# A change to a kernel

A Trainium2 kernel in raw Bass. Each change is traced through the code before it is run; then its result is given, and at the end why.

## The inputs

From the reference program:

~~~python
kernel_name = 'mk_gnn_resnorm_d2_gnn_r8_6d0a05'
~~~

The reference program's inputs, by name, type and shape:

~~~text
x: float32 [50000, 16]
src: int32 [850000]
dst: int32 [850000]
edge_type_6: int32 [850000]
edge_type_8: int32 [850000]
L0_gnn_W: float32 [5, 8, 8]
L0_gnn_Bv: float32 [5, 8]
L1_gnn_W1: float32 [8, 16, 16]
L1_gnn_root1: float32 [16, 16]
L1_gnn_b1: float32 [16]
L1_gnn_W2: float32 [8, 16, 16]
L1_gnn_root2: float32 [16, 16]
L1_gnn_b2: float32 [16]
~~~

## The kernel

This version passes the check below. Parts that the changes do not touch are left out, as marked.

~~~python
import concourse.bass as bass
from concourse import mybir
from contextlib import ExitStack
F32 = mybir.dt.float32
BF16 = mybir.dt.bfloat16
U16 = mybir.dt.uint16
I16 = mybir.dt.int16
I32 = mybir.dt.int32
ALU = mybir.AluOpType
ACT = mybir.ActivationFunctionType
AX = mybir.AxisListType
P = 128
FEAT = 16
NODES1 = 50000
EDGES = 850000
CH = 8
NODES0 = NODES1 // CH
ROW0 = CH * FEAT
TYPES0 = 5
RELS = 8
EPS = 1e-5
TILES = 6656
LISTS = P
PER = TILES // LISTS
COLS = PER * P
LAST_VALID = EDGES - (LISTS - 1) * COLS
FULL_TILES = EDGES // P
WINS = -(-NODES1 // P)
STEPS = 7040
SPAN_BITS = 6
SPAN = 1 << SPAN_BITS
SPANS = STEPS // SPAN
GROUP = 8
GROUPS = STEPS // GROUP
RING = 13
RTILES = RING * SPAN
TURNS = TILES // RTILES
HOLD = -(-(WINS - 1 + SPAN - 1) // SPAN)
ACC_WINS = 400
WINS0 = -(-NODES0 // P)
TAIL0 = NODES0 - (WINS0 - 1) * P
SPAN0 = 32
RING0 = 4
RTILES0 = RING0 * SPAN0
BLOCKS0 = TILES // SPAN0
PER_ROUND = 8
TILE_ROUNDS = BLOCKS0 // PER_ROUND
ROUNDS = -(-(FULL_TILES + WINS0) // (SPAN0 * PER_ROUND))
GATES = 220
PARTS = 4
TPW = 7
SETS = WINS0 // TPW
CHUNK = TPW * CH
assert TILES == TURNS * RTILES and TILES * P >= EDGES and STEPS >= FULL_TILES + WINS
assert STEPS - (WINS - 1) <= TILES and ACC_WINS >= WINS - 1 + GROUP and WINS0 == SETS * TPW
assert ROUNDS * PER_ROUND <= GATES and HOLD + 1 < RING and RING0 >= 3
class Steps:
    def __init__(self, eng, sem, done=0):
        self.eng, self.sem, self.n, self.done = eng, sem, 0, done
    def __call__(self, ins):
        ins.then_inc(self.sem, 1)
        self.n += 1
    def wait(self):
        self.eng.wait_ge(self.sem, self.done + self.n)
class Scope:
    def __init__(self, nc, ctx, prefix):
        self.nc, self.ctx, self.prefix = nc, ctx, prefix
        self.sems = []
        ctx.callback(self.clear)
    def clear(self):
        if self.sems:
            self.nc.clear_and_free_semaphores(self.sems)
            self.nc.all_engine_barrier()
    def sb(self, name, shape, dt=F32):
        return self.ctx.enter_context(self.nc.sbuf_tensor(f"{self.prefix}_{name}", shape, dt))
    def ps(self, name, shape):
        return self.ctx.enter_context(self.nc.psum_tensor(f"{self.prefix}_{name}", shape, F32))
    def sem(self, name):
        self.sems.append(self.nc.alloc_semaphore(name=f"{self.prefix}_{name}"))
        return self.sems[-1]
    def block(self):
        return self.ctx.enter_context(self.nc.Block())
def fetch(pool, out, table, idx, count, landed):
    for j in range(count):
        pool.indirect_dma_start(out=out[:, j, :], out_offset=None, in_=table,
                                in_offset=bass.IndirectOffsetOnAxis(ap=idx[:, j:j + 1], axis=0)).then_inc(landed, 16)
def load_x(eng, env, x_sb, landed):
    eng.dma_start(x_sb[:, 0:WINS0 - 1, :], env.x[0:(WINS0 - 1) * P * CH, :]
                  .rearrange("(t n o) b -> n t (o b)", n=P, o=CH)).then_inc(landed, 16)
    eng.dma_start(x_sb[0:TAIL0, WINS0 - 1, :], env.x[(WINS0 - 1) * P * CH:NODES1, :]
                  .rearrange("(n o) b -> n (o b)", o=CH)).then_inc(landed, 16)
LIST_PARTS = ((0, 112), (112, 127))
def load_list(eng, to, frm, landed):
    for a, z in LIST_PARTS:
        eng.dma_start(to[a:z, :], frm[a * COLS:z * COLS].rearrange("(p c) -> p c", c=COLS)).then_inc(landed, 16)
    eng.dma_start(to[LISTS - 1:LISTS, 0:LAST_VALID],
                  frm[(LISTS - 1) * COLS:EDGES].rearrange("(p c) -> p c", p=1)).then_inc(landed, 16)
def stage_edges(nc, env):
    width = TYPES0 * ROW0
    with ExitStack() as ctx:
        s = Scope(nc, ctx, "ed")
        src = s.sb("src", [P, COLS], I32)
        typ6 = s.sb("typ6", [P, COLS], I32)
        typ8 = s.sb("typ8", [P, COLS], I32)
        flat = s.sb("flat", [P, COLS])
        x_sb = s.sb("x_sb", [P, WINS0, ROW0])
# ... lines 107 to 135 left out
        got = s.sb("got", [P, SPAN // PARTS, P], I32)
        pad = s.sb("pad", [16, (TILES * P - EDGES) // 16], I32)
        turn_ps = [s.ps(f"turn_ps{b}", [P, 512]) for b in range(2)]
        mul_ps = s.ps("mul_ps", [P, 2, 512])
        bend_ps = s.ps("bend_ps", [P, 512])
        wide_ps = [s.ps(f"wide_ps{b}", [P, 4, P]) for b in range(2)]
        small_in, x_in, last_in, src_in, type6_in, type8_in, dst_stored, padded, iotas = map(s.sem, (
            "small_in", "x_in", "last_in", "src_in", "type6_in", "type8_in", "dst_stored", "padded", "iotas"))
        mix_ready, staged, turned, back, multiplied, read_out, step = map(s.sem, (
            "mix_ready", "staged", "turned", "back", "multiplied", "read_out", "step"))
        below_ready, bend_ready, steps_ready, tables_ready, tables_out, tables_back = map(s.sem, (
            "below_ready", "bend_ready", "steps_ready", "tables_ready", "tables_out", "tables_back"))
        got_in, got_ready, got_turned, got_used = [s.sem(f"got_in{b}") for b in range(PARTS)], s.sem("got_ready"), s.sem(
            "got_turned"), s.sem("got_used")
        idx0_ready, idx1_ready, wide_turned, wide_read, idx_out = map(s.sem, (
            "idx0_ready", "idx1_ready", "wide_turned", "wide_read", "idx_out"))
        stored = [s.sem(f"stored{b}") for b in range(2)]
        block = s.block()
        table0 = env.table0.rearrange("(n r) f -> n (r f)", n=NODES0)
        batches = PER // 4
        half, part = SPAN // 2, SPAN // PARTS
        @block.sync
        def _(sp):
            sp.wait_ge(padded, 1)
            strided = env.dst[0:FULL_TILES * P].rearrange("(t q) -> t q", q=P)[:, P - 1:P]
            for a, z in LIST_PARTS:
                sp.dma_start(last_i[a:z, :], strided[a * PER:z * PER, :].rearrange("(p k) q -> p (k q)", k=PER)
                             ).then_inc(last_in, 16)
            left = FULL_TILES - (LISTS - 1) * PER
            sp.dma_start(last_i[LISTS - 1:LISTS, 0:left], strided[(LISTS - 1) * PER:, :].rearrange(
                "(p k) q -> p (k q)", k=left)).then_inc(last_in, 16)
            sp.wait_ge(padded, 2)
            load_x(sp, env, x_sb, x_in)
            sp.dma_start(env.dst_d[0:EDGES].rearrange("(a b) -> a b", a=2000),
                         env.dst.rearrange("(a b) -> a b", a=2000)).then_inc(dst_stored, 16)
            sp.dma_start(env.dst_d[EDGES:].rearrange("(a b) -> a b", a=16), pad[:, :]).then_inc(dst_stored, 16)
            sp.dma_start(env.gate_t[0:1, 0:BLOCKS0], env.dst[0:(BLOCKS0 - 1) * SPAN0 * P + 1]
                         [0::SPAN0 * P].rearrange("(a k) -> a k", a=1)).then_inc(dst_stored, 16)
            sp.wait_ge(padded, 5)
            load_list(sp, src, env.src, src_in)
            load_list(sp, typ6, env.type6, type6_in)
            load_list(sp, typ8, env.type8, type8_in)
            for t in range(WINS0):
                rows = TAIL0 if t == WINS0 - 1 else P
                sp.wait_ge(read_out, t + 1)
                sp.dma_start(table0[t * P:t * P + rows, :], out[0:rows, t % 2, :]).then_inc(stored[t % 2], 16)
            sp.wait_ge(tables_ready, 1)
            for to, frm in ((env.step_d, step_v), (env.step0_d, step_v0)):
                sp.dma_start(to.rearrange("(p j) -> p j", j=SPAN), frm[0:SPANS, :]).then_inc(tables_out, 16)
            for to, frm in ((env.first_d, first_w), (env.first0_d, first_w0)):
                sp.dma_start(to.rearrange("(p j) -> p j", j=SPAN // GROUP), frm[0:SPANS, :]).then_inc(tables_out, 16)
            sp.dma_start(env.gate_d.rearrange("(p j) -> p j", j=2), gate_w[0:SPANS, :]).then_inc(tables_out, 16)
            sp.dma_start(env.need_d.rearrange("(p j) -> p j", j=1), need[0:SPANS, :]).then_inc(tables_out, 16)
            sp.wait_ge(tables_out, 96)
            for to, frm in ((env.steps, env.step_d), (env.steps0, env.step0_d), (env.firsts, env.first_d),
                            (env.firsts0, env.first0_d), (env.gate_w, env.gate_d), (env.needs, env.need_d)):
                sp.dma_start(to[:, :], frm.rearrange("(a k) -> a k", a=1)).then_inc(tables_back, 16)
            sp.wait_ge(wide_read, batches)
            sp.dma_start(env.idx0_d, typ6[:, :]).then_inc(idx_out, 16)
            sp.wait_ge(wide_read, 2 * batches)
            sp.dma_start(env.idx1_d, typ8[:, :]).then_inc(idx_out, 16)
            sp.wait_ge(idx_out, 32)
            sp.wait_ge(tables_back, 96)
            sp.wait_ge(dst_stored, 48)
            for b in range(2):
                sp.wait_ge(stored[b], 16 * ((WINS0 + 1 - b) // 2))
        @block.gpsimd
        def _(pool):
            nc.gpsimd.iota(win_id[:, :], pattern=[[1, WINS]], base=0, channel_multiplier=0,
                           allow_small_or_imprecise_dtypes=True).then_inc(iotas, 1)
            nc.gpsimd.iota(step_id[:, :], pattern=[[1, SPAN]], base=0, channel_multiplier=SPAN,
                           allow_small_or_imprecise_dtypes=True).then_inc(iotas, 1)
            nc.gpsimd.iota(env.lane_id[:, :], pattern=[[1, P]], base=0, channel_multiplier=0,
                           allow_small_or_imprecise_dtypes=True).then_inc(iotas, 1)
            nc.gpsimd.iota(env.rel_id[:, :], pattern=[[1, RELS]], base=0, channel_multiplier=0,
                           allow_small_or_imprecise_dtypes=True).then_inc(iotas, 1)
            pool.wait_ge(steps_ready, 1)
            pool.wait_ge(dst_stored, 48)
            rows = env.dst_d.rearrange("(t q) -> t q", q=P)
            for b in range(PARTS):
                if b:
                    pool.wait_ge(got_turned, b * part // 4)
                fetch(pool, got[0:SPANS], rows, step_i[0:SPANS, b * part:(b + 1) * part], part, got_in[b])
        @block.scalar
        def _(act):
            for i in range(CH):
                act.dma_start(rep[i * FEAT:(i + 1) * FEAT, :],
                              env.w0[i:i + 1, :].to_broadcast([FEAT, TYPES0 * CH])).then_inc(small_in, 16)
            act.dma_start(bias_in[:, :], env.b0.rearrange("(a t) o -> a (t o)", a=1)).then_inc(small_in, 16)
            act.dma_start(env.ident[:, :], env.eye).then_inc(small_in, 16)
            act.wait_ge(x_in, 32)
            def stage(t):
                if t > 1:
                    act.wait_ge(turned, t - 1)
                nc.scalar.copy(xt[:, t % 2, :], x_sb[:, t, :]).then_inc(staged, 1)
            stage(0)
            for t in range(WINS0):
                if t + 1 < WINS0:
                    stage(t + 1)
                act.wait_ge(turned, t + 1)
                if t > 1:
                    act.wait_ge(multiplied, t - 1)
                nc.scalar.copy(x_turned[:, t % 2, :], turn_ps[t % 2][:, 0:P]).then_inc(back, 1)
                act.wait_ge(multiplied, t + 1)
                if t > 1:
                    act.wait_ge(stored[t % 2], 16 * (t // 2))
                nc.scalar.copy(out[:, t % 2, 0:512], mul_ps[:, 0, :])
                nc.scalar.copy(out[:, t % 2, 512:width], mul_ps[:, 1, 0:width - 512]).then_inc(read_out, 1)
            def turned_lists(to, done):
                view = to[:, :].rearrange("q (p k) -> q k p", k=PER)
                for n in range(batches):
                    act.wait_ge(wide_turned, done + n + 1)
                    nc.scalar.copy(view[:, 4 * n:4 * n + 4, :], wide_ps[n % 2][:, :, :]).then_inc(wide_read, 1)
            act.wait_ge(idx0_ready, 1)
            turned_lists(typ6, 0)
            by_step = env.local[:, :].rearrange("e (p j) -> e j p", j=SPAN)
            for n in range(SPAN // 4):
                act.wait_ge(got_turned, n + 1)
                nc.scalar.copy(by_step[:, 4 * n:4 * n + 4, :], turn_ps[n % 2][:, :].rearrange(
                    "e (j p) -> e j p", j=4)[:, :, 0:SPANS]).then_inc(got_used, 1)
            act.wait_ge(idx1_ready, 1)
            turned_lists(typ8, batches)
        @block.tensor
        def _(pe):
            pe.wait_ge(small_in, 16 * (CH + 2))
            pe.wait_ge(below_ready, 1)
            nc.tensor.matmul(bend_ps[:, 0:WINS], ones[:, :], below[:, :], start=True, stop=True
                             ).then_inc(bend_ready, 1)
            pe.wait_ge(mix_ready, 1)
            def turn(t):
                pe.wait_ge(staged, t + 1)
                if t > 1:
                    pe.wait_ge(back, t - 1)
                nc.tensor.transpose(turn_ps[t % 2][:, 0:P], xt[:, t % 2, :], env.ident[:, :]).then_inc(turned, 1)
            turn(0)
            for t in range(WINS0):
                if t + 1 < WINS0:
                    turn(t + 1)
                pe.wait_ge(back, t + 1)
                if t:
                    pe.wait_ge(read_out, t)
                for k, (a, z) in enumerate(((0, 512), (512, width))):
                    nc.tensor.matmul(mul_ps[:, k, 0:z - a], x_turned[:, t % 2, :], mix[:, a:z], start=True, stop=False)
                    last = nc.tensor.matmul(mul_ps[:, k, 0:z - a], one_row[:, :], bias_row[:, a:z],
                                            start=False, stop=True)
                last.then_inc(multiplied, 1)
            def turn_lists(ready, done):
                pe.wait_ge(ready, 1)
                for n in range(batches):
                    if done + n > 1:
                        pe.wait_ge(wide_read, done + n - 1)
                    for j in range(4):
                        k = 4 * n + j
                        last = nc.tensor.transpose(wide_ps[n % 2][:, j, :], flat[:, k * P:(k + 1) * P], env.ident[:, :])
                    last.then_inc(wide_turned, 1)
            turn_lists(idx0_ready, 0)
            pe.wait_ge(back, WINS0)
            for n in range(SPAN // 4):
                if n % (part // 4) == 0:
                    pe.wait_ge(got_ready, n // (part // 4) + 1)
                if n > 1:
                    pe.wait_ge(got_used, n - 1)
                for j in range(4):
                    k = (4 * n + j) % part
                    last = nc.tensor.transpose(turn_ps[n % 2][:, j * P:j * P + SPANS],
                                               got[0:SPANS, k, :].bitcast(F32), env.ident[0:SPANS, 0:SPANS])
                last.then_inc(got_turned, 1)
            turn_lists(idx1_ready, batches)
        @block.vector
        def _(dve):
            st = Steps(dve, step)
            nc.vector.memset(last_i[:, :], NODES1).then_inc(padded, 1)
            nc.vector.memset(x_sb[:, WINS0 - 1, :], 0.0)
            nc.vector.memset(pad[:, :], NODES1)
            nc.vector.memset(env.gate_t[:, :], NODES1).then_inc(padded, 1)
            nc.vector.memset(src[:, LAST_VALID:], 0).then_inc(padded, 1)
            nc.vector.memset(typ6[:, LAST_VALID:], 0).then_inc(padded, 1)
            nc.vector.memset(typ8[:, LAST_VALID:], 0).then_inc(padded, 1)
            nc.vector.memset(one_row[:, :], 1.0)
            st(nc.vector.memset(ones[:, :], 1.0))
# ... lines 316 to 322 left out
            for a, z in ((0, 256), (256, WINS)):
# ... lines 324 to 329 left out
                st.wait()
            dve.sem_inc(below_ready, 1)
            dve.wait_ge(small_in, 16 * (CH + 2))
            st(nc.vector.tensor_reduce(lane[:, :], env.ident[:, :].rearrange("p (o b) -> p b o", b=FEAT),
# ... lines 334 to 340 left out
            st.wait()
            dve.sem_inc(mix_ready, 1)
            dve.wait_ge(bend_ready, 1)
            st(nc.vector.tensor_tensor(bend[:, :], bend_ps[:, 0:WINS], win_id[:, :], ALU.add))
            st.wait()
            lasts = WINS - 1
            for b in range(2):
                view = cmp[:, 0:half * lasts].rearrange("p (j w) -> p j w", w=lasts)
                st(nc.vector.tensor_tensor(view, bend[:, 0:lasts].unsqueeze(1).to_broadcast([P, half, lasts]),
                                           step_id[:, b * half:(b + 1) * half].unsqueeze(2)
                                           .to_broadcast([P, half, lasts]), ALU.is_lt))
                st.wait()
                st(nc.vector.tensor_reduce(step_w[:, b * half:(b + 1) * half], view, AX.X, ALU.add))
                st.wait()
            st(nc.vector.tensor_tensor(step_t[:, :], step_id[:, :], step_w[:, :], ALU.subtract))
            st.wait()
            st(nc.vector.tensor_copy(step_i[:, :], step_t[:, :]))
            st.wait()
            dve.sem_inc(steps_ready, 1)
            grouped = step_w[:, :].rearrange("p (g j) -> p g j", j=GROUP)
            st(nc.vector.tensor_tensor(step_c[:, :].rearrange("p (g j) -> p g j", j=GROUP), grouped,
# ... lines 362 to 409 left out
def stage_sum0(nc, env):
    with ExitStack() as ctx:
        s = Scope(nc, ctx, "s0")
        rows = s.sb("rows", [P, RTILES0, ROW0])
        idx = s.sb("idx", [P, RING0, SPAN0], I32)
# ... lines 415 to 418 left out
        start, free, hot_ready, multiplied, added = map(s.sem, ("start", "free", "hot_ready", "multiplied", "added"))
        idx_in = [s.sem(f"idx_in{b}") for b in range(RING0)]
        landed = [s.sem(f"landed{b}") for b in range(RING0)]
# ... lines 422 to 425 left out
            def load(k):
                return eng.value_load(gate[0:1, bass.ds(k, 1)])
# ... lines 428 to 435 left out
        def _(sp):
            def body(b, turn, k):
                sp.wait_ge(free, k + 1)
                sp.dma_start(idx[:, b, :], env.idx0_d[:, bass.ds(k * SPAN0, SPAN0)]).then_inc(idx_in[b], 16)
            each_block(sp, env.gate_t, NODES0, TILE_ROUNDS, body)
        @block.gpsimd
        def _(pool):
            pool.wait_ge(start, 1)
            def body(b, turn, k):
                pool.wait_ge(idx_in[b], (turn + 1) * 16)
                pool.sem_inc(claimed, 1)
                fetch(pool, rows[:, b * SPAN0:(b + 1) * SPAN0], env.table0, idx[:, b], SPAN0, landed[b])
            each_block(pool, env.gate_t, NODES0, TILE_ROUNDS, body)
        @block.tensor
        def _(pe):
            pe.wait_ge(start, 1)
            pe.sem_inc(free, 2)
            def body(b, turn, k):
                with pe.If(pe.value_load(env.gate_t[0:1, bass.ds(k, 1)]) < NODES0):
                    pe.wait_ge(landed[b], (turn + 1) * (16 * SPAN0))
                for g in range(per):
                    _, where = nc.values_load_multi_w_load_instructions(
                        env.steps0[0:1, bass.ds(k * SPAN0 + g * GROUP, GROUP)], engines=[pe.engine],
                        min_val=0, max_val=RTILES0 * GROUP - 1)
                    pe.wait_ge(hot_ready, k * per + g + 1)
                    pe.wait_ge(added, k * per + g + 1)
                    for c in range(2):
                        nc.tensor.matmul(ps[g % 2][:, c * 512:(c + 1) * 512], zero[:, 0:P], zero[:, :],
                                         start=True, stop=False, skip_group_check=True)
                    for j, v in enumerate(where):
                        last = nc.tensor.matmul(ps[g % 2][:, bass.ds((v % GROUP) * ROW0, ROW0)], hot[:, g % 2, j, :],
                                                rows[:, bass.ds(v // GROUP, 1), :].rearrange("e a f -> e (a f)"),
                                                start=False, stop=True, skip_group_check=True)
                    last.then_inc(multiplied, 1)
                pe.sem_inc(free, 1)
            each_block(pe, env.gate_w, WINS0, ROUNDS, body)
        @block.vector
        def _(dve):
            nc.vector.memset(zero[:, :], 0.0)
            nc.vector.memset(env.acc0[:, :, :], 0.0)
            nc.vector.tensor_copy(iota_ps[:, 0:P], env.lane_id[:, :])
            nc.vector.memset(rows[:, :, :], 0.0).then_inc(start, 1)
            dve.wait_ge(start, 1)
            dve.sem_inc(added, 2)
            def body(b, turn, k):
                def add(g):
                    first = dve.value_load(env.firsts0[0:1, bass.ds(k * per + g, 1)], min_val=0, max_val=WINS0)
                    at = env.acc0[:, bass.ds(first, GROUP), :]
                    dve.wait_ge(multiplied, k * per + g + 1)
                    dve.wait_ge(added, k * per + g + 2)
                    nc.vector.tensor_tensor(at, at, ps[g % 2][:, :].rearrange("n (w f) -> n w f", f=ROW0),
                                            ALU.add).then_inc(added, 1)
                for g in range(per):
                    if g > 1:
                        add(g - 2)
                    local = env.local[:, bass.ds(k * SPAN0 + g * GROUP, GROUP)]
                    nc.vector.tensor_tensor(hot[:, g % 2, :, :], iota_ps[:, 0:P].unsqueeze(1).to_broadcast(
                        [P, GROUP, P]), local.unsqueeze(2).to_broadcast([P, GROUP, P]), ALU.is_equal
                        ).then_inc(hot_ready, 1)
                add(per - 2)
                add(per - 1)
            each_block(dve, env.gate_w, WINS0, ROUNDS, body)
# ... lines 498 to 516 left out
class Table:
    def __init__(self, nc, env, s, values, weights, table, root_d, root_sb, by_window):
        self.nc, self.env, self.values = nc, env, values
        self.root_d, self.root_sb, self.by_window = root_d, root_sb, by_window
# ... lines 521 to 536 left out
    def load_weights(self, eng):
        for i in range(CH):
            eng.dma_start(self.rep[i * FEAT:(i + 1) * FEAT, 0:RELS * FEAT].rearrange("b (r c) -> b r c", c=FEAT),
                          self.w.rearrange("r b c -> b r c")).then_inc(self.weights_in, 16)
            eng.dma_start(self.rep[i * FEAT:(i + 1) * FEAT, RELS * FEAT:], self.root).then_inc(self.weights_in, 16)
    def make_mix(self, dve):
        nc, st = self.nc, Steps(dve, self.mix_step)
# ... lines 544 to 555 left out
    def pe(self, pe):
        nc = self.nc
        pe.wait_ge(self.mix_ready, 1)
        def turn(t):
            pe.wait_ge(self.staged, t + 1)
            if t > 1:
                pe.wait_ge(self.back, t - 1)
            nc.tensor.transpose(self.turn_ps[t % 2][:, 0:P], self.xt[:, t % 2, :],
                                self.env.ident[:, :]).then_inc(self.turned, 1)
# ... lines 565 to 579 left out
        def stage(t):
            if t > 1:
                act.wait_ge(self.turned, t - 1)
            nc.scalar.copy(self.xt[:, t % 2, :], self.values[:, t, :]).then_inc(self.staged, 1)
        def turn_back(t):
            act.wait_ge(self.turned, t + 1)
            if t > 1:
                act.wait_ge(self.multiplied, t - 1)
            nc.scalar.copy(self.x_turned[:, t % 2, :], self.turn_ps[t % 2][:, 0:P]).then_inc(self.back, 1)
# ... lines 589 to 600 left out
    def dve(self, dve):
        nc = self.nc
        for t in range(WINS0):
            dve.wait_ge(self.multiplied, t + 1)
            if t > 1:
                dve.wait_ge(self.stored[t % 2], (t // 2) * self.per_tile())
            nc.vector.tensor_copy(self.out[:, t % 2, 512:1024], self.mul_ps[t % 2][:, 1, :])
            to = self.out[:, t % 2, 1024:] if self.root_d is not None else self.root_sb[:, t, :]
            nc.vector.tensor_copy(to, self.mul_ps[t % 2][:, 2, 0:ROW0]).then_inc(self.read_rest, 1)
    def per_tile(self):
        return 16 if self.root_d is None else 32
    def sp(self, sp):
        for t in range(WINS0):
            rows = TAIL0 if t == WINS0 - 1 and not self.by_window else P
            sp.wait_ge(self.read_out, t + 1)
            sp.wait_ge(self.read_rest, t + 1)
            at = slice(t * P * CH, t * P * CH + rows * CH)
            pattern = "(o n) c -> n o c" if self.by_window else "(n o) c -> n o c"
            sp.dma_start(self.flat[at, :].rearrange(pattern, o=CH), self.out[0:rows, t % 2, 0:self.width]
                         .rearrange("n (o c) -> n o c", o=CH)).then_inc(self.stored[t % 2], 16)
            if self.root_d is not None:
                at = slice(t * P * CH, (t + 1) * P * CH)
                sp.dma_start(self.root_d[at, :].rearrange("(n o) c -> n (o c)", o=CH),
                             self.out[:, t % 2, self.width:]).then_inc(self.stored[t % 2], 16)
        for b in range(2):
            sp.wait_ge(self.stored[b], self.per_tile() * ((WINS0 + 1 - b) // 2))
def stage_x1(nc, env, weights, table):
    slots = WINS0 * CH
    with ExitStack() as ctx:
# ... lines 630 to 638 left out
        def _(sp):
            sp.wait_ge(zeroed, 1)
            load_x(sp, env, x_sb, loaded)
            tb.load_weights(sp)
            sp.wait_ge(x1_ready, 1)
            sp.dma_start(env.x1_d.rearrange("(t n o) b -> n t (o b)", n=P, o=CH), x_sb[:, :, :]).then_inc(x1_stored, 16)
            tb.sp(sp)
            sp.wait_ge(x1_stored, 16)
        @block.scalar
        def _(act):
            act.wait_ge(var_ready, 1)
            nc.scalar.activation(var[:, :], var[:, :], ACT.Sqrt).then_inc(rooted, 1)
            tb.act(act)
        @block.tensor
        def _(pe):
            tb.pe(pe)
        @block.vector
        def _(dve):
            st = Steps(dve, step)
            nc.vector.memset(x_sb[:, WINS0 - 1, :], 0.0).then_inc(zeroed, 1)
            tb.make_mix(dve)
            dve.wait_ge(loaded, 32)
            layer0 = env.acc0[:, 0:WINS0, :]
            st(nc.vector.tensor_tensor(x_sb[:, :, :], x_sb[:, :, :], layer0, ALU.add))
            st.wait()
            def root():
                dve.sem_inc(var_ready, 1)
                dve.wait_ge(rooted, 1)
            layer_norm(nc, st, x_sb[:, :, :].rearrange("p t (o b) -> p (t o) b", b=FEAT),
                       layer0.rearrange("p t (o b) -> p (t o) b", b=FEAT), mean[:, :], var[:, :], slots, root)
            dve.sem_inc(x1_ready, 1)
            dve.sem_inc(tb.values_ready, 1)
            tb.dve(dve)
class Norm:
    def __init__(self, nc, env, s, ps):
        self.nc, self.env = nc, env
# ... lines 675 to 683 left out
        small = ps[:, 3584:4096]
        self.ends_ps = small[0:RELS, 0:2 * P].rearrange("r (j p) -> r j p", j=2)
        self.start_ps = small[:, 2 * P:2 * P + 2 * RELS].rearrange("p (j r) -> p j r", j=2)
        self.wide_ps = small[:, 0:2 * P].rearrange("p (j q) -> p j q", j=2)
        self.turn_ps = [ps[:, b * 512:(b + 1) * 512].rearrange("q (k p) -> q k p", k=4) for b in (5, 6)]
        self.before = s.sb("before", [P, 1], I32)
        self.after = s.sb("after", [P, 1], I32)
# ... lines 691 to 694 left out
        self.back_row = s.sb("back_row", [P, P])
        self.ends = s.sb("ends", [P, 2, RELS])
        self.carry_in = s.sb("carry_in", [RELS, 2, P])
        self.carry_row = s.sb("carry_row", [RELS, 2, P])
        self.start_row = s.sb("start_row", [RELS, 2, P])
        self.start = s.sb("start", [P, 2, RELS])
        (self.padded, self.type_in, self.dst_in, self.summed, self.wide_ready, self.wide_turned, self.turned,
         self.rows_ready, self.returned, self.step, self.norm_ready, self.list_turned, self.list_read) = map(s.sem, (
             "padded", "type_in", "dst_in", "summed", "wide_ready", "wide_turned", "turned", "rows_ready", "returned",
             "nstep", "norm_ready", "list_turned", "list_read"))
        self.batches = PER // 4
    def sp(self, sp):
        env = self.env
        sp.wait_ge(self.padded, 1)
        sp.dma_start(self.count[:, :].bitcast(I32), env.dst_d.rearrange("(p c) -> p c", c=COLS)
                     ).then_inc(self.dst_in, 16)
        sp.dma_start(self.before[1:P, :], env.dst_d[0:(P - 1) * COLS].rearrange("(p c) -> p c", c=COLS)
                     [:, COLS - 1:COLS]).then_inc(self.dst_in, 16)
        sp.dma_start(self.after[0:P - 1, :], env.dst_d[COLS:P * COLS].rearrange("(p c) -> p c", c=COLS)
                     [:, 0:1]).then_inc(self.dst_in, 16)
        load_list(sp, self.norm[:, :].bitcast(I32), env.type8, self.type_in)
    def pe(self, pe):
# ... lines 717 to 724 left out
        for j in range(2):
            nc.tensor.transpose(self.start_ps[:, j, :], self.start_row[:, j, :],
                                ident[0:RELS, 0:RELS]).then_inc(self.returned, 1)
        pe.wait_ge(self.norm_ready, 1)
        for n in range(self.batches):
# ... lines 730 to 735 left out
    def act(self, act):
        view = self.env.big0[:, :].rearrange("q (p k) -> q k p", k=PER)
        for n in range(self.batches):
            act.wait_ge(self.list_turned, n + 1)
            self.nc.scalar.copy(view[:, 4 * n:4 * n + 4, :], self.turn_ps[n % 2]).then_inc(self.list_read, 1)
    def dve(self, dve):
        nc, env = self.nc, self.env
        st = Steps(dve, self.step)
        nc.vector.memset(self.before[:, :], -1)
        nc.vector.memset(self.after[:, :], NODES1 + 1)
        nc.vector.memset(self.norm[:, :].bitcast(I32)[:, LAST_VALID:], 0).then_inc(self.padded, 1)
        dst = self.count[:, :].bitcast(I32)
# ... lines 748 to 763 left out
        for seg, col in ((self.in_first, first), (self.in_last, last)):
            st(nc.vector.tensor_scalar(seg, dst, col, -float(2 * RELS), ALU.is_equal, ALU.mult))
        st.wait()
        dve.sem_inc(self.wide_ready, 1)
        dve.wait_ge(self.type_in, 48)
        st(nc.vector.tensor_copy(self.rel, typ))
# ... lines 770 to 772 left out
        st.wait()
        for r in range(RELS):
            for j, seg in enumerate((self.in_first, self.in_last)):
                st(nc.vector.tensor_scalar(self.junk, seg, float(r - 2 * RELS), 0.0, ALU.is_equal, ALU.add,
                                           accum_out=self.ends[:, j, r:r + 1]))
                st.wait()
# ... lines 779 to 784 left out
        st.wait()
        dve.sem_inc(self.summed, 1)
        dve.wait_ge(self.turned, 2)
        cont = self.cont_row[0:RELS, 1:P]
        st(nc.vector.tensor_tensor(self.carry_in[:, 0, 1:P], cont, self.ends_ps[:, 1, 0:P - 1], ALU.mult))
        st(nc.vector.tensor_tensor(self.carry_in[:, 1, 0:P - 1], cont, self.ends_ps[:, 0, 1:P], ALU.mult))
        st.wait()
        st(nc.vector.tensor_tensor_scan(self.carry_row[:, 0, :], self.pass_row[0:RELS, :], self.carry_in[:, 0, :], 0.0,
                                        ALU.mult, ALU.add))
        st(nc.vector.tensor_tensor_scan(self.carry_row[:, 1, ::-1], self.back_row[0:RELS, ::-1],
                                        self.carry_in[:, 1, ::-1], 0.0, ALU.mult, ALU.add))
        st.wait()
        st(nc.vector.tensor_copy(self.start_row[:, 0, :], self.carry_row[:, 0, :]))
        st(nc.vector.tensor_tensor(self.start_row[:, 1, 0:P - 1], self.carry_row[:, 0, 1:P],
                                   self.carry_row[:, 1, 0:P - 1], ALU.add))
        st.wait()
        dve.sem_inc(self.rows_ready, 1)
        dve.wait_ge(self.returned, 2)
        st(nc.vector.tensor_copy(self.start[:, :, :], self.start_ps[:, :, :]))
        st.wait()
        count = self.count
        for r in range(RELS):
            st(nc.vector.tensor_scalar(self.mine, self.rel, float(r), None, ALU.is_equal))
            st.wait()
            st(nc.vector.tensor_tensor_scan(count[:, :], self.keep[:, 0:COLS], self.mine, self.start[:, 0, r:r + 1],
                                            ALU.mult, ALU.add))
            st.wait()
            st(nc.vector.tensor_tensor_scan(count[:, ::-1], self.keep[:, COLS:0:-1], count[:, ::-1],
                                            self.start[:, 1, r:r + 1], ALU.mult, ALU.max))
            st.wait()
            st(nc.vector.copy_predicated(self.norm[:, :], self.mine.bitcast(U16), count[:, :]))
            st.wait()
        st(nc.vector.tensor_scalar_max(self.norm[:, :], self.norm[:, :], 1.0))
        st.wait()
        st(nc.vector.reciprocal(self.norm[:, :], self.norm[:, :]))
        st.wait()
        dve.sem_inc(self.norm_ready, 1)
    def carry_col(self, st, dst, j):
        col = self.start[:, j, 0:1]
        at = 0 if j == 0 else COLS - 1
        st(self.nc.vector.tensor_copy(col, dst[:, at:at + 1]))
        return col
def stage_layer(nc, env, name, table, bias, first_layer):
    with ExitStack() as ctx:
        s = Scope(nc, ctx, name)
        rows = s.sb("rows", [P, RTILES, FEAT])
        idx = s.sb("idx", [P, RING, SPAN], I32)
        hot = s.sb("hot", [P, 2, GROUP, P])
        zero = s.sb("zero", [1, P])
        bias_in = s.sb("bias_in", [P, FEAT])
        ps = s.ps("ps", [P, 8 * 512])
        free, claimed, started, hot_ready, multiplied, added, scaled, root_in, other_in, bias_added = map(
            s.sem, ("free", "claimed", "started", "hot_ready", "multiplied", "added", "scaled",
                    "root_in", "other_in", "bias_added"))
        idx_in = [s.sem(f"idx_in{b}") for b in range(RING)]
        landed = [s.sem(f"landed{b}") for b in range(RING)]
        norm = Norm(nc, env, s, ps) if first_layer else None
        sums = [ps[:, b * 512:b * 512 + GROUP * FEAT] for b in range(2)]
        lane_ps = ps[:, 2 * 512:2 * 512 + P]
        acc, root = env.acc, env.root
        per = SPAN // GROUP
        by_node = lambda d: d.rearrange("(w n) f -> n w f", n=P)
        block = s.block()
        @block.sync
        def _(sp):
            for b in range(RING):
                sp.dma_start(idx[:, b, :], env.idx1_d[:, b * SPAN:(b + 1) * SPAN]).then_inc(idx_in[b], 16)
            if norm:
                norm.sp(sp)
            sp.dma_start(bias_in[:, :], bias.rearrange("(a c) -> a c", a=1).to_broadcast([P, FEAT])
                         ).then_inc(root_in, 16)
            sp.wait_ge(started, 1)
            if first_layer:
                sp.dma_start(root, by_node(env.root1_d)).then_inc(root_in, 16)
            else:
                sp.dma_start(env.x1, by_node(env.x1_d)).then_inc(other_in, 16)
            with sp.Fori(0, TURNS - 1) as i:
                for b in range(RING):
                    sp.wait_ge(landed[b], (i + 1) * (16 * SPAN))
                    sp.dma_start(idx[:, b, :], env.idx1_d[:, bass.ds((i + 1) * RTILES + b * SPAN, SPAN)]
                                 ).then_inc(idx_in[b], 16)
            if not first_layer:
                sp.wait_ge(other_in, 16)
        @block.gpsimd
        def _(pool):
            pool.sem_inc(free, RING)
            with pool.Fori(0, TURNS) as i:
                for b in range(RING):
                    pool.wait_ge(idx_in[b], (i + 1) * 16)
                    pool.wait_ge(free, i * RING + b + 1)
                    pool.sem_inc(claimed, 1)
                    fetch(pool, rows[:, b * SPAN:(b + 1) * SPAN], table, idx[:, b], SPAN, landed[b])
        @block.scalar
        def _(act):
            if norm:
                norm.act(act)
                act.wait_ge(norm.list_read, norm.batches)
            with act.Fori(0, TURNS) as i:
                for b in range(RING):
                    act.wait_ge(landed[b], (i + 1) * (16 * SPAN))
                    for j in range(SPAN):
                        at = rows[:, b * SPAN + j, :]
                        last = nc.scalar.activation(at, at, ACT.Copy,
                                                    scale=env.big0[:, bass.ds((i * RING + b) * SPAN + j, 1)])
                    last.then_inc(scaled, 1)
        @block.tensor
        def _(pe):
            if norm:
                norm.pe(pe)
            pe.wait_ge(started, 1)
            def span(m):
                for g in range(per):
                    _, where = nc.values_load_multi_w_load_instructions(
                        env.steps[0:1, bass.ds(m * SPAN + g * GROUP, GROUP)], engines=[pe.engine],
                        min_val=0, max_val=RTILES * GROUP - 1)
                    pe.wait_ge(hot_ready, m * per + g + 1)
                    pe.wait_ge(added, m * per + g + 1)
                    nc.tensor.matmul(sums[g % 2], zero[:, :], zero[:, :], start=True, stop=False,
                                     skip_group_check=True)
                    for j, v in enumerate(where):
                        last = nc.tensor.matmul(sums[g % 2][:, bass.ds((v % GROUP) * FEAT, FEAT)], hot[:, g % 2, j, :],
                                                rows[:, bass.ds(v // GROUP, 1), :].rearrange("e a f -> e (a f)"),
                                                start=False, stop=True, skip_group_check=True)
                    last.then_inc(multiplied, 1)
            def wait_tiles(m):
                need = pe.value_load(env.needs[0:1, bass.ds(m, 1)], min_val=1, max_val=TURNS * RING)
                pe.wait_ge(scaled, need)
            with pe.Fori(0, HOLD) as m:
                wait_tiles(m)
                span(m)
            with pe.Fori(HOLD, SPANS) as m:
                wait_tiles(m)
                span(m)
                pe.sem_inc(free, 1)
        @block.vector
        def _(dve):
            if norm:
                norm.dve(dve)
                dve.wait_ge(norm.list_read, norm.batches)
            nc.vector.memset(zero[:, :], 0.0)
            nc.vector.memset(acc[:, :, :], 0.0)
            nc.vector.tensor_copy(lane_ps, env.lane_id[:, :]).then_inc(started, 1)
            dve.wait_ge(started, 1)
            dve.sem_inc(added, 2)
            def span(m):
                def add(g):
                    first = dve.value_load(env.firsts[0:1, bass.ds(m * per + g, 1)], min_val=0, max_val=WINS - 1)
                    at = acc[:, bass.ds(first, GROUP), :]
                    dve.wait_ge(multiplied, m * per + g + 1)
                    dve.wait_ge(added, m * per + g + 2)
                    nc.vector.tensor_tensor(at, at, sums[g % 2].rearrange("n (w f) -> n w f", f=FEAT), ALU.add
                                            ).then_inc(added, 1)
                for g in range(per):
                    if g > 1:
                        add(g - 2)
                    local = env.local[:, bass.ds(m * SPAN + g * GROUP, GROUP)]
                    nc.vector.tensor_tensor(hot[:, g % 2, :, :], lane_ps.unsqueeze(1).to_broadcast([P, GROUP, P]),
                                            local.unsqueeze(2).to_broadcast([P, GROUP, P]), ALU.is_equal
                                            ).then_inc(hot_ready, 1)
                add(per - 2)
                add(per - 1)
            with dve.Fori(0, SPANS) as m:
                span(m)
            dve.wait_ge(root_in, 32 if first_layer else 16)
            nc.vector.tensor_tensor(root, root, bias_in[:, :].unsqueeze(1).to_broadcast([P, CH * WINS0, FEAT]),
                                    ALU.add).then_inc(bias_added, 1)
            dve.wait_ge(bias_added, 1)
            dve.wait_ge(added, GROUPS + 2)
            nodes = acc[:, 0:CH * WINS0, :]
            nc.vector.tensor_tensor(nodes, nodes, root, ALU.add).then_inc(bias_added, 1)
            dve.wait_ge(bias_added, 2)
            if first_layer:
                nc.vector.tensor_scalar(nodes, nodes, 0.0, None, ALU.max).then_inc(bias_added, 1)
                dve.wait_ge(bias_added, 3)
def stage_middle(nc, env, weights, table):
    with ExitStack() as ctx:
        s = Scope(nc, ctx, "mid")
        values = env.acc[:, 0:CH * WINS0, :].rearrange("n (t o) f -> n t (o f)", o=CH)
        root = env.root.rearrange("n (t o) f -> n t (o f)", o=CH)
        tb = Table(nc, env, s, values, weights, table, None, root, True)
        block = s.block()
        @block.sync
        def _(sp):
            tb.load_weights(sp)
            tb.sp(sp)
        @block.scalar
        def _(act):
            tb.act(act)
        @block.tensor
        def _(pe):
            tb.pe(pe)
        @block.vector
        def _(dve):
            tb.make_mix(dve)
            dve.sem_inc(tb.values_ready, 1)
            tb.dve(dve)
def stage_output(nc, env):
    with ExitStack() as ctx:
        s = Scope(nc, ctx, "end")
        big = s.sb("big", [P, CHUNK, FEAT])
        stat1 = s.sb("stat1", [P, CHUNK])
        stat2 = s.sb("stat2", [P, CHUNK])
        step, asked, answered, finished, stored = map(s.sem, ("step", "asked", "answered", "finished", "stored"))
        block = s.block()
        @block.sync
        def _(sp):
            for c in range(TPW):
                sp.wait_ge(finished, c + 1)
                a, z = c * CHUNK, min((c + 1) * CHUNK, WINS - 1)
                sp.dma_start(env.out[a * P:z * P, :].rearrange("(w n) f -> n w f", n=P), env.acc[:, a:z, :]
                             ).then_inc(stored, 16)
            rest = NODES1 - (WINS - 1) * P
            sp.dma_start(env.out[(WINS - 1) * P:NODES1, :], env.acc[0:rest, WINS - 1, :]).then_inc(stored, 16)
            sp.wait_ge(stored, 16 * (TPW + 1))
        @block.scalar
        def _(act):
            for c in range(TPW):
                here = env.acc[:, c * CHUNK:(c + 1) * CHUNK, :]
                act.wait_ge(asked, c * 3 + 1)
                nc.scalar.activation(big[:, :, :], here, ACT.Exp).then_inc(answered, 1)
                act.wait_ge(asked, c * 3 + 2)
                nc.scalar.activation(stat1[:, :], stat1[:, :], ACT.Ln).then_inc(answered, 1)
                act.wait_ge(asked, c * 3 + 3)
                nc.scalar.activation(stat2[:, :], stat2[:, :], ACT.Sqrt).then_inc(answered, 1)
        @block.vector
        def _(dve):
            st = Steps(dve, step)
            stat = lambda v: v.unsqueeze(2).to_broadcast([P, CHUNK, FEAT])
            for c in range(TPW):
                here = env.acc[:, c * CHUNK:(c + 1) * CHUNK, :]
                x1 = env.x1[:, c * CHUNK:(c + 1) * CHUNK, :]
                def ask(n):
                    dve.sem_inc(asked, 1)
                    dve.wait_ge(answered, c * 3 + n)
                st(nc.vector.tensor_reduce(stat1[:, :], here, AX.X, ALU.max))
                st.wait()
                st(nc.vector.tensor_tensor(here, here, stat(stat1[:, :]), ALU.subtract))
                st.wait()
                ask(1)
                st(nc.vector.tensor_reduce(stat1[:, :], big[:, :, :], AX.X, ALU.add))
                st.wait()
                ask(2)
                st(nc.vector.tensor_tensor(here, here, stat(stat1[:, :]), ALU.subtract))
                st.wait()
                st(nc.vector.tensor_tensor(here, here, x1, ALU.add))
                st.wait()
                layer_norm(nc, st, here, big[:, :, :], stat1[:, :], stat2[:, :], CHUNK, lambda: ask(3))
                dve.sem_inc(finished, 1)
class Env:
    pass
def gnn_layers(nc, x, src, dst, type6, type8, w0, b0, w1, root1, bias1, w2, root2, bias2, eye, out):
    env = Env()
    env.x, env.src, env.dst, env.type6, env.type8, env.eye, env.out = x, src, dst, type6, type8, eye, out
    env.w0, env.b0 = w0, b0
    dram = lambda name, shape, dt=F32: nc.dram_tensor(name, shape, dt, kind="Internal").ap()
    env.dst_d = dram("dst_d", (TILES * P,), I32)
    env.idx0_d = dram("idx0_d", (P, TILES), I32)
    env.idx1_d = dram("idx1_d", (P, TILES), I32)
    env.step_d = dram("step_d", (STEPS,), I16)
    env.step0_d = dram("step0_d", (STEPS,), I16)
    env.first_d = dram("first_d", (GROUPS,), I32)
    env.first0_d = dram("first0_d", (GROUPS,), I32)
    env.gate_d = dram("gate_d", (GATES,), I32)
    env.need_d = dram("need_d", (SPANS,), I32)
    env.table0 = dram("table0", (NODES0 * TYPES0, ROW0))
    nodes = WINS0 * CH * P
    table1 = dram("table1", (NODES1 * RELS, FEAT))
    table2 = dram("table2", (nodes * RELS, FEAT))
    env.root1_d = dram("root1_d", (nodes, FEAT))
    env.x1_d = dram("x1_d", (nodes, FEAT))
    with ExitStack() as ctx:
        ctx.enter_context(nc.allow_non_contiguous_dma(reason="single columns of the edge list; nodes by window"))
        s = Scope(nc, ctx, "all")
        env.ident = s.sb("ident", [P, P])
        env.lane_id = s.sb("lane_id", [P, P])
        env.rel_id = s.sb("rel_id", [P, RELS])
        env.local = s.sb("local", [P, STEPS], BF16)
        env.steps = s.sb("steps", [1, STEPS], I16)
        env.firsts = s.sb("firsts", [1, GROUPS], I32)
        env.needs = s.sb("needs", [1, SPANS], I32)
        with ExitStack() as early:
            e = Scope(nc, early, "early")
            env.steps0 = e.sb("steps0", [1, STEPS], I16)
            env.firsts0 = e.sb("firsts0", [1, GROUPS], I32)
            env.gate_w = e.sb("gate_w", [1, GATES], I32)
            env.gate_t = e.sb("gate_t", [1, GATES], I32)
            stage_edges(nc, env)
            env.acc0 = e.sb("acc0", [P, WINS0 + GROUP, ROW0])
            stage_sum0(nc, env)
            stage_x1(nc, env, (w1, root1), table1)
        env.big0 = s.sb("big0", [P, COLS])
        env.big1 = s.sb("big1", [P, COLS])
        env.big2 = s.sb("big2", [P, COLS])
        env.big3 = s.sb("big3", [P, COLS + 8])
        env.acc = env.big1[:, 0:ACC_WINS * FEAT].rearrange("n (w f) -> n w f", f=FEAT)
        env.root = env.big2[:, 0:CH * WINS0 * FEAT].rearrange("n (w f) -> n w f", f=FEAT)
        env.x1 = env.big3[:, 0:CH * WINS0 * FEAT].rearrange("n (w f) -> n w f", f=FEAT)
# ... lines 1082 to 1085 left out
def kernel(**inputs):
    import numpy as _np
    import concourse.bacc as _bacc
    from concourse import mybir as _mybir
    from concourse.bass_utils import run_bass_kernel_spmd as _run
    nc = _bacc.Bacc("TRN2", target_bir_lowering=False, num_devices=1)
    names = ["x", "src", "dst", "edge_type_6", "edge_type_8", "L0_gnn_W", "L0_gnn_Bv", "L1_gnn_W1",
             "L1_gnn_root1", "L1_gnn_b1", "L1_gnn_W2", "L1_gnn_root2", "L1_gnn_b2", "eye"]
    arrays, args = {}, []
    for name in names:
        a = _np.eye(P, dtype=_np.float32) if name == "eye" else _np.asarray(inputs[name])
        if name == "L0_gnn_W":
            a = a.transpose(2, 0, 1).reshape(CH, TYPES0 * CH)
        a = _np.ascontiguousarray(a)
        arrays[f"in_{name}_dram"] = a
        args.append(nc.dram_tensor(f"in_{name}_dram", a.shape, _mybir.dt.from_np(a.dtype), kind="ExternalInput").ap())
    args.append(nc.dram_tensor("out_0_dram", (NODES1, FEAT), _mybir.dt.float32, kind="ExternalOutput").ap())
# ... lines 1103 to 1106 left out
~~~

## The check

Each version is built for the chip and then run in the instruction-level simulator with its race detector on. The run must end, and the outputs must be finite and agree with the reference within bounds. A version can fail by a data race, a semaphore race, a deadlock, NaN or inf, wrong values, a read of memory that it has not written, or a refusal by the build. The simulator fills memory that was never written with NaN and refuses most reads of bytes that still belong to an earlier tile.

## Change 1, to the kernel above

~~~diff
--- before.py
+++ after.py
@@ -33,6 +33,8 @@
 GROUP = 8
 GROUPS = STEPS // GROUP
 RING = 13
+BY_SP = 1
+BY_POOL = SPAN - BY_SP
 RTILES = RING * SPAN
 TURNS = TILES // RTILES
 HOLD = -(-(WINS - 1 + SPAN - 1) // SPAN)
@@ -193,7 +195,7 @@
             sp.wait_ge(wide_read, batches)
             sp.dma_start(env.idx0_d, typ6[:, :]).then_inc(idx_out, 16)
             sp.wait_ge(wide_read, 2 * batches)
-            sp.dma_start(env.idx1_d, typ8[:, :]).then_inc(idx_out, 16)
+            sp.dma_start(env.idx1_d[:, 0:TILES], typ8[:, :]).then_inc(idx_out, 16)
             sp.wait_ge(idx_out, 32)
             sp.wait_ge(tables_back, 96)
             sp.wait_ge(dst_stored, 48)
@@ -830,6 +832,7 @@
         rows = s.sb("rows", [P, RTILES, FEAT])
         idx = s.sb("idx", [P, RING, SPAN], I32)
         hot = s.sb("hot", [P, 2, GROUP, P])
+        row_idx = s.sb("row_idx", [1, 2, P], I32)
         zero = s.sb("zero", [1, P])
         bias_in = s.sb("bias_in", [P, FEAT])
         ps = s.ps("ps", [P, 8 * 512])
@@ -838,31 +841,64 @@
                     "root_in", "other_in", "bias_added"))
         idx_in = [s.sem(f"idx_in{b}") for b in range(RING)]
         landed = [s.sem(f"landed{b}") for b in range(RING)]
+        rows_in = [s.sem(f"rows_in{b}") for b in range(RING)]
+        row_idx_in, rows_claimed = s.sem("row_idx_in"), s.sem("rows_claimed")
         norm = Norm(nc, env, s, ps) if first_layer else None
         sums = [ps[:, b * 512:b * 512 + GROUP * FEAT] for b in range(2)]
         lane_ps = ps[:, 2 * 512:2 * 512 + P]
         acc, root = env.acc, env.root
         per = SPAN // GROUP
+        table_rows = NODES1 * RELS
         by_node = lambda d: d.rearrange("(w n) f -> n w f", n=P)
         block = s.block()
         @block.sync
         def _(sp):
-            for b in range(RING):
-                sp.dma_start(idx[:, b, :], env.idx1_d[:, b * SPAN:(b + 1) * SPAN]).then_inc(idx_in[b], 16)
+            def load_idx(n, b):
+                at = bass.ds(n * SPAN, SPAN) if not isinstance(n, int) else slice(n * SPAN, (n + 1) * SPAN)
+                sp.dma_start(idx[:, b, :], env.idx1_d[:, at]).then_inc(idx_in[b], 16)
+            def load_row_idx(n, half):
+                at = bass.ds(n * SPAN + BY_POOL, 1) if not isinstance(n, int) else slice(
+                    n * SPAN + BY_POOL, (n + 1) * SPAN)
+                sp.dma_start(row_idx[:, half, :], env.idx1_d[:, at].rearrange("q a -> a q")).then_inc(row_idx_in, 16)
+            def turn(i):
+                for b in range(RING):
+                    n = i * RING + b
+                    half = n % 2 if isinstance(i, int) else bass.ds(n % 2, 1)
+                    sp.wait_ge(row_idx_in, 16 * (n + 1))
+                    load_row_idx(n + 1, (n + 1) % 2 if isinstance(i, int) else bass.ds((n + 1) % 2, 1))
+                    sp.wait_ge(free, n + 1)
+                    sp.sem_inc(rows_claimed, 1)
+                    for c in range(P // 4):
+                        _, where = nc.values_load_multi_w_load_instructions(
+                            row_idx[0:1, half, 4 * c:4 * c + 4], engines=[sp.engine],
+                            min_val=0, max_val=table_rows - 1)
+                        for j, v in enumerate(where):
+                            q = 4 * c + j
+                            sp.dma_start(rows[q:q + 1, b * SPAN + BY_POOL, :], table[bass.ds(v, 1), :]
+                                         ).then_inc(rows_in[b], 16)
+                    if isinstance(i, int) and n == 0:
+                        continue
+                    sp.wait_ge(landed[b - 1], (16 * BY_POOL) * ((i + 1) if b else i))
+                    load_idx(n + RING - 1, (b - 1) % RING)
+            for b in range(RING - 1):
+                load_idx(b, b)
+            load_row_idx(0, 0)
             if norm:
                 norm.sp(sp)
             sp.dma_start(bias_in[:, :], bias.rearrange("(a c) -> a c", a=1).to_broadcast([P, FEAT])
                          ).then_inc(root_in, 16)
+            load_idx(RING - 1, RING - 1)
+            turn(0)
             sp.wait_ge(started, 1)
             if first_layer:
                 sp.dma_start(root, by_node(env.root1_d)).then_inc(root_in, 16)
             else:
                 sp.dma_start(env.x1, by_node(env.x1_d)).then_inc(other_in, 16)
-            with sp.Fori(0, TURNS - 1) as i:
-                for b in range(RING):
-                    sp.wait_ge(landed[b], (i + 1) * (16 * SPAN))
-                    sp.dma_start(idx[:, b, :], env.idx1_d[:, bass.ds((i + 1) * RTILES + b * SPAN, SPAN)]
-                                 ).then_inc(idx_in[b], 16)
+            with sp.Fori(1, TURNS) as i:
+                turn(i)
+            for b in range(RING):
+                sp.wait_ge(idx_in[b], 16 * (TURNS + 1))
+            sp.wait_ge(row_idx_in, 16 * (TURNS * RING + 1))
             if not first_layer:
                 sp.wait_ge(other_in, 16)
         @block.gpsimd
@@ -873,7 +909,7 @@
                     pool.wait_ge(idx_in[b], (i + 1) * 16)
                     pool.wait_ge(free, i * RING + b + 1)
                     pool.sem_inc(claimed, 1)
-                    fetch(pool, rows[:, b * SPAN:(b + 1) * SPAN], table, idx[:, b], SPAN, landed[b])
+                    fetch(pool, rows[:, b * SPAN:(b + 1) * SPAN], table, idx[:, b], BY_POOL, landed[b])
         @block.scalar
         def _(act):
             if norm:
@@ -881,7 +917,8 @@
                 act.wait_ge(norm.list_read, norm.batches)
             with act.Fori(0, TURNS) as i:
                 for b in range(RING):
-                    act.wait_ge(landed[b], (i + 1) * (16 * SPAN))
+                    act.wait_ge(landed[b], (i + 1) * (16 * BY_POOL))
+                    act.wait_ge(rows_in[b], (i + 1) * (16 * BY_SP * P))
                     for j in range(SPAN):
                         at = rows[:, b * SPAN + j, :]
                         last = nc.scalar.activation(at, at, ACT.Copy,
@@ -1039,7 +1076,7 @@
     dram = lambda name, shape, dt=F32: nc.dram_tensor(name, shape, dt, kind="Internal").ap()
     env.dst_d = dram("dst_d", (TILES * P,), I32)
     env.idx0_d = dram("idx0_d", (P, TILES), I32)
-    env.idx1_d = dram("idx1_d", (P, TILES), I32)
+    env.idx1_d = dram("idx1_d", (P, TILES + RTILES), I32)
     env.step_d = dram("step_d", (STEPS,), I16)
     env.step0_d = dram("step0_d", (STEPS,), I16)
     env.first_d = dram("first_d", (GROUPS,), I32)
~~~

### Trace

1. Hunks in order.
 - Constants: BY_SP = 1, BY_POOL = 63.
 - stage_edges: the store of typ8 now goes to `env.idx1_d[:, 0:TILES]`.
 - stage_layer: new SBUF `row_idx` [1, 2, 128] I32, new semaphores `rows_in[0..12]`, `row_idx_in`, `rows_claimed`, and `table_rows`.
 - Sync block: the index loads become `load_idx`, plus `load_row_idx` and `turn`. SP now loads the last tile row of each span by 128 single-row DMAs, and three kinds of final wait are added.
 - Pool fetches BY_POOL columns per span.
 - ScalarE waits on `landed` at 16 * 63 and on `rows_in` at 16 * 128 per turn.
 - `idx1_d` grows to TILES + RTILES columns.

2. Constants by hand: RTILES = 13 * 64 = 832, TURNS = 6656 / 832 = 8, TURNS * RING = 104 spans (n = 0..103). SPANS = 110. HOLD = ceil(453 / 64) = 8.

3. Store of idx1_d. The view [128, 6656] matches typ8 [128, COLS = 6656]. Columns 6656..7487 get no writer in the printed lines. Their readers are followed in step 7.

4. Space. The growth is 1024 bytes per partition. The printed tensors add up as follows.
 - The four bigs are 106528, rows 53248, idx 3328, hot 8192, zero and bias 576.
 - ident, lane_id and rel_id are 1056, local 14080, steps 14080, firsts 3520, needs 440, row_idx 1024.
 - This makes 206072. Norm's printed tensors add about 3720, giving 209792 against about 208 KiB.
 - Some Norm tensors stand in lines left out, so the total cannot be formed. The printed sum fits.

5. `row_idx` halves. `sp.wait_ge(row_idx_in, 16 * (n + 1))` comes before `load_row_idx(n + 1, ...)`. At n = 0 it waits for 16, with one load issued. At n = 1 it waits for 32, with two issued. Only one such DMA is in flight at a wait, so the count cannot be met by a later one. Could the load of n + 1 overwrite a half still being read? That half was read for span n - 1 by SP's own register loads, whose values addressed DMAs that SP issued before this point. The program order on SP closes it. With a `bass.ds` half the destination is [1, 1, 128] against [1, 128] in the source. Whether the builder accepts the extra unit dimension is not settled by printed lines, and no verdict is drawn from it.

6. SP row loads. `sp.wait_ge(free, n + 1)` guards the write to slot b, as on pool. `pool.sem_inc(free, RING)` gives 13, so n = 0..12 pass. n = 13 needs PE's first increment, which comes after span m = 8. PE supplies 110 - 8 = 102 increments, 115 in total, against the 104 needed at n = 103.
 - Is there a cycle between turn(0) and `started`? turn(0) needs only `free` (13), `row_idx_in` and `landed[0..11]`. Pool needs `idx_in[0..12]`, all loaded before turn(0). `norm.sp` is also issued before it. No cycle.
 - `rows_in[b]` gains 128 * 16 = 2048 per turn. ScalarE waits for (i + 1) * 2048, and the next turn's DMAs into b wait on `free`, which follows the scaled rows. The full count is therefore exact. The Trainium skill's DMA page says only the full increment means that all data landed, and the code waits for it. The last value is 16384, below the 26624 that stage_sum0 already reaches.
 - Columns: pool writes b * 64 .. b * 64 + 62 and SP writes b * 64 + 63. They are disjoint.

7. Prefetched indices. `load_idx(n + RING - 1, (b - 1) % RING)` follows the wait on `landed[b - 1]`.
 - At n = 1 it waits for landed[0] >= 1008 and loads span 13 into slot 0.
 - At n = 13 (i = 1, b = 0) it waits for landed[-1], which is landed[12], >= 1008, and loads span 25 into slot 12.
 - At n = 103 (i = 7, b = 12) it waits for landed[11] >= 8064 and loads span 115 into slot 11.
 - Each slot is overwritten only after its gathers landed, so no overwrite race exists.
 - Spans 104..115 and the row load for span 104 read columns at or above 6656, inside the 7488 but never written. The values are integers that only go to idx and row_idx and are never used as addresses. A strict check could object to these reads, so this remains an open risk.

8. The final waits: `for b in range(RING): sp.wait_ge(idx_in[b], 16 * (TURNS + 1))`, so 144 for each of 13 slots, which is 9 loads each or 117 loads. How many are issued?
 - Initially `for b in range(RING - 1): load_idx(b, b)` issues 12 and `load_idx(RING - 1, RING - 1)` issues 1.
 - In `turn`, n = 0 takes `continue`, so n = 1..103 issue 103, for spans 13..115.
 - The total is 116, one short of 117.

9. Which slot is short? Slot 12 is loaded at b = 0 only. `(0 - 1) % 13` = 12, for n = 13, 26, ..., 91, that is i = 1..7, as i = 0 is skipped. These are 7 loads (spans 25, 38, ..., 103), and span 12 from the start makes 8. Thus `idx_in[12]` ends at 128. Slot 0 gets its initial load and one at b = 1 of each of the eight turns, so 9 and 144. Slots 1..11 likewise reach 144. Does anything else raise `idx_in[12]`? Only `load_idx` names it. Hence the wait for 144 on slot 12 can never be met, and SP stays there in the first layer.

10. `sp.wait_ge(row_idx_in, 16 * (TURNS * RING + 1))`: one initial load plus 104 in turns is 105, and the wait is 16 * 105. This one would close, but it stands behind the unmet wait.

11. Other engines. ScalarE's wait of 1008 per turn matches 63 gathers. Pool's waits for `idx_in[12]` reach only 8 * 16 = 128, which is available. All other engines can therefore finish the layer while SP stands, and the block never ends.

12. Weighing. The unmet wait on `idx_in[12]` (128 against 144) is certain on every schedule. Ahead of it in time stand only possible objections: the reads of unwritten DRAM columns of step 7 and the unit dimension of step 5. The forecast is a hang of the sync engine at the end of the first layer.

Verdict before the run: it deadlocks (chance of passing: 4 in 100).

### Result

The version read memory that it had not written, or went out of bounds.

~~~text
RuntimeError: Attempt to read data for DRAM tensor idx1_d accessed memory that's uninitialized
~~~

## Trying a fix

Step 7 met this fault as an open risk: `idx1_d` in the message is the tensor whose columns from 6656 on `env.idx1_d[:, 0:TILES]` leaves unwritten, and `load_idx` and `load_row_idx` read there. They need writing. Steps 8 and 9 give the hang behind it, mended too.

~~~diff
--- before.py
+++ after.py
@@ -197,5 +197,6 @@
             sp.wait_ge(wide_read, 2 * batches)
             sp.dma_start(env.idx1_d[:, 0:TILES], typ8[:, :]).then_inc(idx_out, 16)
-            sp.wait_ge(idx_out, 32)
+            sp.dma_start(env.idx1_d[:, TILES:TILES + RTILES], typ8[:, 0:RTILES]).then_inc(idx_out, 16)
+            sp.wait_ge(idx_out, 48)
             sp.wait_ge(tables_back, 96)
             sp.wait_ge(dst_stored, 48)
@@ -898,5 +899,5 @@
                 turn(i)
             for b in range(RING):
-                sp.wait_ge(idx_in[b], 16 * (TURNS + 1))
+                sp.wait_ge(idx_in[b], 16 * (TURNS + (1 if b < RING - 1 else 0)))
             sp.wait_ge(row_idx_in, 16 * (TURNS * RING + 1))
             if not first_layer:
~~~

The second store fills columns 6656 to 7487 with valid indices from `typ8`, and 48 counts all three stores on `idx_out`. The slots 0 to 11 end at 144 and slot 12 at 128, which the final waits now ask for. No SBUF is added. What remains is a race or wrong value in the last turn or the second layer, which the first failure may have hidden; the ordering by `free` and `landed` makes that less likely than a pass. Chance of passing: 77 in 100.

The patched version passed the check.

The run confirms both hunks together: no unwritten read remains, and both layers end. Neither hunk was run alone, nor the patched version on a chip. For the unwritten read the first hunk only satisfies the check, since the values it stores are loaded and never used. The second hunk removes a wait that could not be met. Both keep SP's row loads and the prefetch, and one DRAM store is added, counted by `idx_out`. Columns 7424 to 7487 of that store have no printed reader.

## Why change 1 failed

The deciding rule is the check's own: a version can fail by reading memory that it has not written, whatever becomes of the values. Before the change, the store filled all TILES columns and the index loads stopped there.

`load_idx(n + RING - 1, (b - 1) % RING)` reads span n + 12. At n = 92 (i = 7, b = 1) that is the first span past TILES, and likely the read that raised the error. It precedes the final waits, so it hid the second fault. There the rule is that a wait for at least a count ends only if that many increments are issued: slot 12 is refilled at b = 0 only, and `turn(0)` skips that refill.

On a chip the unwritten columns would only fill `idx` and `row_idx`, never an address: checker only for this fault. The hang would hold on a chip too (not run).

The trace in hindsight. Steps 7 and 12 went wrong in the ranking. Step 7 found the columns "never written", then called their reads "an open risk" because the values are never used as addresses. Use is irrelevant: a DMA load is itself a read. Step 12 put these reads among "only possible objections", although it saw that they stand ahead of the final wait. They happen on every schedule from n = 92, so they are as certain as the hang and earlier.

Step 7's bound of reads is right, and steps 8 and 9 count correctly. That second fault is real by their count, and the patched version asks `idx_in[12]` for 128; no run showed the hang by itself. The run settles the unit dimension that step 5 rightly left open: the failing version reached the simulator, so the builder took it. Step 1 miscounts: the diff adds two kinds of final wait, on `idx_in` and on `row_idx_in`, not three; the wait on `other_in` was already there. Step 6 says without support that `stage_sum0` already reaches 26624: the `pe.If` on `env.gate_t` shows that blocks may be skipped, so that count is only a ceiling. Nothing later rests on either.

To carry over. When a prefetch runs past the written part of a DRAM buffer, fill the added columns first or stop the loads before them; a load of them fails this check even if its values are never used.
